# Consolidating the TensorE queue's semaphore waits in a hand-synchronised attention and FFN block

A Trainium2 kernel in raw Bass, reviewed for correctness before it was run.

## The reference

~~~python
import numpy as np
import jax
import jax.numpy as jnp
def _softmax(x, axis=-1):
    return jax.nn.softmax(x, axis=axis)
def _gelu(x):
    return jax.nn.gelu(x, approximate=True)
def _silu(x):
    return jax.nn.silu(x)
def _sigmoid(x):
    return jax.nn.sigmoid(x)
def _layernorm(x, axis=-1, eps=1e-05):
    m = jnp.mean(x, axis=axis, keepdims=True)
    v = jnp.var(x, axis=axis, keepdims=True)
    return (x - m) / jnp.sqrt(v + eps)
def _scatter_add(tgt, idx, src, axis=0):
    return tgt.at[idx].add(src)
def _segment_sum(src, seg, n):
    return jax.ops.segment_sum(src, seg, n)
kernel_name = 'mk_conv_preact_d1_conv_nhwc768_r4_1a7e5a'
def setup_inputs(seed: int=0):
    np.random.seed(seed)
    _w = jnp.asarray
    def _rec_inputs():
        import jax
        import jax.numpy as jnp
        _gk = jax.random.key(seed)
        x = -0.0005963 + 1.001 * jax.random.normal(jax.random.fold_in(_gk, 1), (2, 16, 32, 192), jnp.float32)
        return x
    x = _rec_inputs()
    def _L0_conv_setup():
        import jax, jax.numpy as jnp
        import numpy as np
        D_MODEL = 192
        N_HEADS = 12
        HEAD_DIM = D_MODEL // N_HEADS
        FFN_DIM = 768
        MAX_WAVELENGTH = 10000.0
        ROPE_PERCENT = 0.5
        NORM_EPS = 1e-05
        def _layernorm(x, g, b):
            mu = jnp.mean(x, axis=-1, keepdims=True)
            var = jnp.mean(jnp.square(x - mu), axis=-1, keepdims=True)
            return (x - mu) * jax.lax.rsqrt(var + NORM_EPS) * g + b
        def _apply_p_rope(x, positions):
            half = HEAD_DIM // 2
            rope_angles = int(ROPE_PERCENT * HEAD_DIM) // 2
            fraction = 2.0 * jnp.arange(rope_angles, dtype=jnp.float32) / HEAD_DIM
            timescale = jnp.concatenate([MAX_WAVELENGTH ** fraction, jnp.full((half - rope_angles,), jnp.inf, dtype=jnp.float32)])
            angles = positions[:, None].astype(jnp.float32) / timescale[None, :]
            sin = jnp.sin(angles)[None, None]
            cos = jnp.cos(angles)[None, None]
            x1, x2 = jnp.split(x, 2, axis=-1)
            return jnp.concatenate([x1 * cos - x2 * sin, x2 * cos + x1 * sin], axis=-1)
        def _forward(hidden_state, wq, bq, wk, bk, wv, bv, wo, bo, attn_biases, ln1_g, ln1_b, ln3_g, ln3_b, w1, b1, w2, b2):
            B, C, S, D = hidden_state.shape
            T = C * S
            flat = hidden_state.reshape(B, T, D)
            ni = _layernorm(flat, ln1_g, ln1_b)
            scaling = HEAD_DIM ** (-0.5)
            q = (ni @ wq + bq) * scaling
            k = ni @ wk + bk
            v = ni @ wv + bv
            to_heads = lambda t: t.reshape(B, T, N_HEADS, HEAD_DIM).transpose(0, 2, 1, 3)
            q, k, v = (to_heads(q), to_heads(k), to_heads(v))
            positions = jnp.arange(T)
            k = _apply_p_rope(k, positions)
            q = _apply_p_rope(q, positions)
            scores = jnp.einsum('bhtd,bhsd->bhts', q, k)
            variate_ids = positions // S
            same = (variate_ids[:, None] == variate_ids[None, :]).astype(scores.dtype)
            variate_bias = same[None, :, :] * attn_biases[:, 0][:, None, None] + (1.0 - same[None, :, :]) * attn_biases[:, 1][:, None, None]
            scores = scores + variate_bias[None]
            probs = jax.nn.softmax(scores, axis=-1)
            attn = jnp.einsum('bhts,bhsd->bhtd', probs, v)
            attn = attn.transpose(0, 2, 1, 3).reshape(B, T, D)
            attn = attn @ wo + bo
            flat = flat + attn
            ff_in = _layernorm(flat, ln3_g, ln3_b)
            ff = jax.nn.gelu(ff_in @ w1 + b1, approximate=False) @ w2 + b2
            flat = flat + ff
            return flat.reshape(B, C, S, D)
        key = jax.random.key(seed)
        ks = jax.random.split(key, 12)
        B, C, S = (2, 16, 32)
        init = lambda k, shape: jax.random.normal(k, shape, dtype=jnp.float32) * 0.02
        return {'hidden_state': jax.random.normal(ks[0], (B, C, S, D_MODEL), dtype=jnp.float32), 'wq': init(ks[1], (D_MODEL, D_MODEL)), 'bq': jnp.zeros((D_MODEL,), jnp.float32), 'wk': init(ks[2], (D_MODEL, D_MODEL)), 'bk': jnp.zeros((D_MODEL,), jnp.float32), 'wv': init(ks[3], (D_MODEL, D_MODEL)), 'bv': jnp.zeros((D_MODEL,), jnp.float32), 'wo': init(ks[4], (D_MODEL, D_MODEL)), 'bo': jnp.zeros((D_MODEL,), jnp.float32), 'attn_biases': init(ks[5], (N_HEADS, 2)), 'ln1_g': jnp.ones((D_MODEL,), jnp.float32), 'ln1_b': jnp.zeros((D_MODEL,), jnp.float32), 'ln3_g': jnp.ones((D_MODEL,), jnp.float32), 'ln3_b': jnp.zeros((D_MODEL,), jnp.float32), 'w1': init(ks[6], (D_MODEL, FFN_DIM)), 'b1': jnp.zeros((FFN_DIM,), jnp.float32), 'w2': init(ks[7], (FFN_DIM, D_MODEL)), 'b2': jnp.zeros((D_MODEL,), jnp.float32)}
    _L0_conv_all = _L0_conv_setup()
    _L0_conv_in = {k: v for k, v in _L0_conv_all.items() if k in ('wq', 'bq', 'wk', 'bk', 'wv', 'bv', 'wo', 'bo', 'attn_biases', 'ln1_g', 'ln1_b', 'ln3_g', 'ln3_b', 'w1', 'b1', 'w2', 'b2')}
    del _L0_conv_all
    return {'x': x, 'L0_conv_wq': _L0_conv_in['wq'], 'L0_conv_bq': _L0_conv_in['bq'], 'L0_conv_wk': _L0_conv_in['wk'], 'L0_conv_bk': _L0_conv_in['bk'], 'L0_conv_wv': _L0_conv_in['wv'], 'L0_conv_bv': _L0_conv_in['bv'], 'L0_conv_wo': _L0_conv_in['wo'], 'L0_conv_bo': _L0_conv_in['bo'], 'L0_conv_attn_biases': _L0_conv_in['attn_biases'], 'L0_conv_ln1_g': _L0_conv_in['ln1_g'], 'L0_conv_ln1_b': _L0_conv_in['ln1_b'], 'L0_conv_ln3_g': _L0_conv_in['ln3_g'], 'L0_conv_ln3_b': _L0_conv_in['ln3_b'], 'L0_conv_w1': _L0_conv_in['w1'], 'L0_conv_b1': _L0_conv_in['b1'], 'L0_conv_w2': _L0_conv_in['w2'], 'L0_conv_b2': _L0_conv_in['b2']}
def reference(x, L0_conv_wq, L0_conv_bq, L0_conv_wk, L0_conv_bk, L0_conv_wv, L0_conv_bv, L0_conv_wo, L0_conv_bo, L0_conv_attn_biases, L0_conv_ln1_g, L0_conv_ln1_b, L0_conv_ln3_g, L0_conv_ln3_b, L0_conv_w1, L0_conv_b1, L0_conv_w2, L0_conv_b2):
    import jax
    import jax.numpy as jnp
    def _L0_conv_ref(hidden_state, wq, bq, wk, bk, wv, bv, wo, bo, attn_biases, ln1_g, ln1_b, ln3_g, ln3_b, w1, b1, w2, b2):
        import jax, jax.numpy as jnp
        import numpy as np
        D_MODEL = 192
        N_HEADS = 12
        HEAD_DIM = D_MODEL // N_HEADS
        FFN_DIM = 768
        MAX_WAVELENGTH = 10000.0
        ROPE_PERCENT = 0.5
        NORM_EPS = 1e-05
        def _layernorm(x, g, b):
            mu = jnp.mean(x, axis=-1, keepdims=True)
            var = jnp.mean(jnp.square(x - mu), axis=-1, keepdims=True)
            return (x - mu) * jax.lax.rsqrt(var + NORM_EPS) * g + b
        def _apply_p_rope(x, positions):
            half = HEAD_DIM // 2
            rope_angles = int(ROPE_PERCENT * HEAD_DIM) // 2
            fraction = 2.0 * jnp.arange(rope_angles, dtype=jnp.float32) / HEAD_DIM
            timescale = jnp.concatenate([MAX_WAVELENGTH ** fraction, jnp.full((half - rope_angles,), jnp.inf, dtype=jnp.float32)])
            angles = positions[:, None].astype(jnp.float32) / timescale[None, :]
            sin = jnp.sin(angles)[None, None]
            cos = jnp.cos(angles)[None, None]
            x1, x2 = jnp.split(x, 2, axis=-1)
            return jnp.concatenate([x1 * cos - x2 * sin, x2 * cos + x1 * sin], axis=-1)
        def _forward(hidden_state, wq, bq, wk, bk, wv, bv, wo, bo, attn_biases, ln1_g, ln1_b, ln3_g, ln3_b, w1, b1, w2, b2):
            B, C, S, D = hidden_state.shape
            T = C * S
            flat = hidden_state.reshape(B, T, D)
            ni = _layernorm(flat, ln1_g, ln1_b)
            scaling = HEAD_DIM ** (-0.5)
            q = (ni @ wq + bq) * scaling
            k = ni @ wk + bk
            v = ni @ wv + bv
            to_heads = lambda t: t.reshape(B, T, N_HEADS, HEAD_DIM).transpose(0, 2, 1, 3)
            q, k, v = (to_heads(q), to_heads(k), to_heads(v))
            positions = jnp.arange(T)
            k = _apply_p_rope(k, positions)
            q = _apply_p_rope(q, positions)
            scores = jnp.einsum('bhtd,bhsd->bhts', q, k)
            variate_ids = positions // S
            same = (variate_ids[:, None] == variate_ids[None, :]).astype(scores.dtype)
            variate_bias = same[None, :, :] * attn_biases[:, 0][:, None, None] + (1.0 - same[None, :, :]) * attn_biases[:, 1][:, None, None]
            scores = scores + variate_bias[None]
            probs = jax.nn.softmax(scores, axis=-1)
            attn = jnp.einsum('bhts,bhsd->bhtd', probs, v)
            attn = attn.transpose(0, 2, 1, 3).reshape(B, T, D)
            attn = attn @ wo + bo
            flat = flat + attn
            ff_in = _layernorm(flat, ln3_g, ln3_b)
            ff = jax.nn.gelu(ff_in @ w1 + b1, approximate=False) @ w2 + b2
            flat = flat + ff
            return flat.reshape(B, C, S, D)
        return _forward(hidden_state, wq, bq, wk, bk, wv, bv, wo, bo, attn_biases, ln1_g, ln1_b, ln3_g, ln3_b, w1, b1, w2, b2)
    def _gn(v, G=32, eps=1e-05):
        B_, H_, W_, C_ = v.shape
        g = v.reshape(B_, H_, W_, G, C_ // G)
        m = jnp.mean(g, axis=(1, 2, 4), keepdims=True)
        s = jnp.var(g, axis=(1, 2, 4), keepdims=True)
        return ((g - m) / jnp.sqrt(s + eps)).reshape(v.shape)
    def _ln_c(v, eps=1e-06):
        m = jnp.mean(v, axis=-1, keepdims=True)
        s = jnp.var(v, axis=-1, keepdims=True)
        return (v - m) / jnp.sqrt(s + eps)
    def _ln_t(v, eps=1e-05):
        m = jnp.mean(v, axis=-1, keepdims=True)
        s = jnp.var(v, axis=-1, keepdims=True)
        return (v - m) / jnp.sqrt(s + eps)
    def _to_tokens(v):
        B_, H_, W_, C_ = v.shape
        return v.reshape(B_, H_ * W_, C_)
    def _from_tokens(t, like):
        return t.reshape(like.shape)
    x = x + _L0_conv_ref(_gn(x), L0_conv_wq, L0_conv_bq, L0_conv_wk, L0_conv_bk, L0_conv_wv, L0_conv_bv, L0_conv_wo, L0_conv_bo, L0_conv_attn_biases, L0_conv_ln1_g, L0_conv_ln1_b, L0_conv_ln3_g, L0_conv_ln3_b, L0_conv_w1, L0_conv_b1, L0_conv_w2, L0_conv_b2)
    return x
_drawn_inputs = setup_inputs
def setup_inputs(seed=0):
    import zlib
    import numpy as np
    out = dict(_drawn_inputs(seed))
    spreads = {'L0_conv_bq': (0.0, 0.8),
     'L0_conv_bk': (0.0, 0.8),
     'L0_conv_bv': (0.0, 0.598),
     'L0_conv_bo': (0.0, 0.369),
     'L0_conv_ln1_g': (1.0, 0.6),
     'L0_conv_ln1_b': (0.0, 0.8),
     'L0_conv_ln3_g': (1.0, 0.6),
     'L0_conv_ln3_b': (0.0, 2.0),
     'L0_conv_b1': (0.0, 0.557),
     'L0_conv_b2': (0.0, 0.331)}
    factors = {'L0_conv_wq': 8.0,
     'L0_conv_wk': 8.0,
     'L0_conv_wv': 8.0,
     'L0_conv_wo': 3.995,
     'L0_conv_attn_biases': 42.727}
    for name, (base, spread) in spreads.items():
        noise = np.random.default_rng([zlib.crc32(name.encode()), seed]).standard_normal(out[name].shape)
        drawn = base * np.exp(spread * noise) if base else spread * noise
        out[name] = jnp.asarray(drawn.astype(out[name].dtype))
    for name, factor in factors.items():
        out[name] = (out[name] * factor).astype(out[name].dtype)
    return out
~~~

## The kernel before

This version passed the check below.

Parts that the change does not touch are left out, as marked.

~~~python
import concourse.bass as bass
from concourse import mybir
from contextlib import ExitStack
fp32 = mybir.dt.float32
fp32r = mybir.dt.float32r
int32 = mybir.dt.int32
ALU = mybir.AluOpType
ACT = mybir.ActivationFunctionType
AX = mybir.AxisListType
P = 128
B, C, S, D = 2, 16, 32, 192
T = C * S
NT = T // P
NH, HD = 12, 16
F = 768
NF = F // P
GROUPS, GW = 32, D // 32
GJ = 4
NG = NH // GJ
EPS = 1e-5
KA, KB = P, D - P
DQK = 2 * D
ROW_BIAS, ROW_MAX, ROWS = 64, 98, 100
VW = 32
COL = {}
# ... lines 26 to 29 left out
NSMALL = _at
NW = 3 * D + D + F
NWS = 3 * D + F
NROW = 3 * D + D + D
NPROB = 12
PER = GJ * NT
EXP_LAG = 24
WORK_BANKS, EXP_BANKS, MAX_BANKS = (0, 1), (2, 3, 4), (5, 6, 7)
def schedule():
# ... lines 39 to 49 left out
    for k in range(B * units):
# ... lines 51 to 58 left out
        if u % PER == PER - 1 and k < B * units - 1:
            put(EXP_LAG + k + 5, ("tr_o", b, u // PER))
    fill = [(1, ("stack", 0, 4)), (2, ("stack", 0, 5)), (3, ("stack", 0, 6)), (4, ("stack", 0, 7)),
            (3, ("proj", 0, NT)), (6, ("proj", 0, NT + 1)), (14, ("wsplit", 0, 1)), (0, ("scale", 1, 0)),
            (16, ("norm1", 1, 0)), (17, ("norm1", 1, 1)), (16, ("low1", 1, 0)), (17, ("low1", 1, 1)),
            (36, ("proj", 1, NT)), (39, ("proj", 1, NT + 1))]
    fill += [(7 + t, ("stats1", 1, t)) for t in range(NT)] + [(12 + t, ("z1", 1, t)) for t in range(NT)]
    fill += [(19 + 2 * n, ("proj", 1, n)) for n in range(NT)] + [(29 + 2 * n, ("tr_qk", 1, n)) for n in range(NG)]
    done = EXP_LAG + units
    fill += [(done + 16, ("tr_attn", 0, 0)), (done + 18, ("tr_attn", 0, 1)), (done + 21, ("out", 0, 0)),
# ... lines 69 to 73 left out
    middle = sorted(((k, step) for k in slots for step in slots[k]), key=lambda at: at[0])
    up0, up1 = ([("up", b, n) for n in range(NF)] for b in range(B))
    tail = (up0[:2] + [("tr_o", B - 1, NG - 1)] + up0[2:3] + [("tr_attn", 1, c) for c in range(2)] + up0[3:5]
            + [("out", 1, n) for n in range(2)] + up0[5:] + [("stats3", 1, t) for t in range(NT)]
            + [("z3", 1, t) for t in range(NT)] + [("down", 0, n) for n in range(2)]
            + [("norm3", 1, 0), ("norm3", 1, 1), ("low3", 1, 0), ("low3", 1, 1)] + up1 + [("down", 1, n) for n in range(2)])
    return head, middle, tail
HEAD, SLOTS, TAIL = schedule()
MIDDLE = [step for _, step in SLOTS]
STEPS = HEAD + MIDDLE + TAIL
GROUP_LIST = [(b, g) for b in range(B) for g in range(NG)]
FILLING = ("wbias", "gn", "norm1", "norm3", "proj", "tr_qk", "stack", "maxrow", "pv", "tr_o", "tr_attn", "out", "up", "down")
def banks():
# ... lines 87 to 89 left out
    for at, step in enumerate(STEPS):
        kind, b, i = step
        if step == MIDDLE[0]:
            free = WORK_BANKS + EXP_BANKS
            given |= {k: last.get(k) for k in MAX_BANKS}
        elif step == ("exp", 0, 0):
            free = WORK_BANKS[1:]
            given |= {k: last.get(k) for k in EXP_BANKS}
        elif at == after_max + 1:
            free = free + MAX_BANKS
        elif step == TAIL[0]:
            free = tuple(range(8))
        if kind not in FILLING:
            continue
        if kind == "pv" and i % PER:
            for table in (bank, turn):
                table[step] = table[(kind, b, i - 1)]
            continue
        if kind == "pv":
            group = NG * b + i // PER
            k = WORK_BANKS[group % 2]
            free = WORK_BANKS[(group + 1) % 2:][:1] + tuple(f for f in free if f not in WORK_BANKS)
        else:
            k = free[n % len(free)]
# ... lines 114 to 119 left out
BANK, TURN, BEFORE, GIVEN, AFTER_MAX = banks()
LATER = {"act": {"norm1": 1, "tr_qk": 1, "maxrow": 1, "pv": 1, "tr_attn": 1, "norm3": 1, "stack": 1},
         "dve": {"proj": 1, "tr_qk": 2, "low1": 2, "low3": 2, "tr_o": 2, "out": 2}}
SLOT_OF = {step: k for k, step in SLOTS}
NEXT = {before: step for step, before in BEFORE.items()}
# ... lines 125 to 131 left out
LOAD_AFTER = {}
for _b, _h in ((_b, _h) for _b in range(B) for _h in range(NH) if _b or _h >= GJ):
    _need = [("tr_qk", _b, _h // GJ)]
    if _b:
        _need.append(("exp", 0, PER * (_h // GJ) + PER - GJ + _h % GJ))
    LOAD_AFTER.setdefault(max(_need, key=STEPS.index), []).append((_b, _h))
NTH = {}
for _s in STEPS:
    NTH[_s] = 1 + sum(1 for t in NTH if t[0] == _s[0])
for _s in STEPS:
    if _s[0] == "pv":
        NTH[_s] = NG * _s[1] + _s[2] // PER + 1
def build(nc, x, small, wa, wb, w2, rows, keyrows, out):
    ctx = ExitStack()
    with ctx:
        def sb(name, shape, dt=fp32):
            return ctx.enter_context(nc.sbuf_tensor(name, shape, dt))
        def sem(name):
            return ctx.enter_context(nc.semaphore(name))
# ... lines 151 to 158 left out
        wb_l = sb("wb_l", [P, NWS], fp32r)
        w2_sb = sb("w2_sb", [P, NF, D])
        rows_sb = sb("rows_sb", [P, NROW])
        keyrows_sb = sb("keyrows_sb", [P, T])
# ... lines 163 to 181 left out
        o_sb = keyrows_sb
        b1_sb = sb("b1_sb", [P, NF])
        sq = sb("sq", [P, GROUPS])
        rec = sb("rec", [P, NT, GJ])
        spare = qk_sb[:, :, :, :].rearrange("p t h d -> p (t h d)").rearrange("p (a t c) -> p a t c", a=2, t=NT)
        attn, flat = spare[:, 0], spare[:, 1]
        hid_sb = sb("hid_sb", [P, B, NF, T])
        sel = n3[0:2]
        stat_g = sb("stat_g", [P, 2, GROUPS])
# ... lines 191 to 197 left out
        ps = [ctx.enter_context(nc.psum_tensor(f"bank{i}", [P, T], fp32))[:, :] for i in range(8)]
        scr = nc.dram_tensor("qk_scratch", (B, NG, 2 * GJ, 3 * HD, T), fp32, kind="Internal").ap()
# ... lines 200 to 202 left out
        w_in = sem("w_in")
        w2_in = sem("w2_in")
        rows_in = sem("rows_in")
        filled = [sem(f"filled{i}") for i in range(8)]
# ... lines 207 to 215 left out
        z_ok = sem("z_ok")
        n1h_ok = sem("n1h_ok")
        n1l_ok = sem("n1l_ok")
        n3h_ok = sem("n3h_ok")
        n3l_ok = sem("n3l_ok")
        at_ok = sem("at_ok")
        wh_ok = [sem(f"wh_ok{i}") for i in range(2)]
        wl_ok = [sem(f"wl_ok{i}") for i in range(2)]
        w_scaled = sem("w_scaled")
        wbias_ok = sem("wbias_ok")
# ... lines 226 to 229 left out
        h_ok = sem("h_ok")
        l_ok = sem("l_ok")
        scr_ok = [sem(f"scr_ok{c}") for c in range(3)]
        st_ok = [sem(f"st_ok{h}") for h in range(NH)]
        st_const = sem("st_const")
        st_bias = sem("st_bias")
        coef_ok = sem("coef_ok")
        max_filled = sem("max_filled")
        max_ok = sem("max_ok")
        split_ok = sem("split_ok")
        mrow_ok = sem("mrow_ok")
        st_max = [sem(f"st_max{g}") for g in range(NG)]
        exp_filled = sem("exp_filled")
        exp_ok = sem("exp_ok")
        o_ok = sem("o_ok")
        attn_ok = sem("attn_ok")
        flat_ok = sem("flat_ok")
        ybo_ok = sem("ybo_ok")
        xb2_ok = sem("xb2_ok")
        res_ok = sem("res_ok")
        hid_ok = sem("hid_ok")
        out_ok = sem("out_ok")
        stored = sem("stored")
        pool_v_ok = sem("pool_v_ok")
        rot_ok = [sem(f"rot_ok{e}") for e in range(2)]
        sel_ok = sem("sel_ok")
        stacked = sem("stacked")
        pv_used = sem("pv_used")
        dve_chain = sem("dve_chain")
        block = ctx.enter_context(nc.Block())
        read = {"wbias": wbias_ok, "norm1": n1l_ok, "tr_attn": at_ok, "norm3": n3l_ok, "proj": proj_ok, "tr_qk": l_ok, "stack": stacked,
                "maxrow": mrow_ok, "pv": o_ok, "tr_o": attn_ok, "out": flat_ok, "up": hid_ok, "down": out_ok}
        def wait_read(eng, step):
            kind, b, n = step
# ... lines 264 to 267 left out
        def wait_filled(eng, step):
            eng.wait_ge(filled[BANK[step]], TURN[step])
        def col(name, rows_=slice(None)):
            return small_sb[rows_, COL[name][0]:COL[name][1]]
        def view(ap, *dims):
            return bass.AP(tensor=ap.tensor, offset=ap.offset, ap=[list(ap.ap[0]), *[list(d) for d in dims]])
        def work(step):
            return ps[BANK[step]]
        WRITES = 48
        ROPES = ([(0, 1), (0, 3)], [(0, 0), (0, 2)] + [(1, t) for t in range(NT)])
# ... lines 278 to 295 left out
        def wait_stacks(eng, b, h):
            if b == 0 and h < GJ:
                eng.wait_ge(stacked, 2 * (h + 1))
            else:
                eng.wait_ge(st_ok[h], 32 * (b + (h >= GJ)))
        def wait_pv(eng, i):
            g, u = divmod(i, PER)
            if u == PER - 1:
                wait_filled(eng, ("pv", g // NG, PER * (g % NG) + u))
            else:
                eng.wait_ge(pv_used, (PER - 1) * g + u + 1)
        PIECES = ((0, 3 * D, 0, col("g1")), (4 * D, 4 * D + F, 3 * D, col("g3")))
        def weights_low(eng, which):
            lo, hi, at, gain = PIECES[which]
            for w, high, dst, c in ((wa_sb, wa_h, wa_l, 0), (wb_sb, wb_h, wb_l, 1)):
                eng.wait_ge(wh_ok[which], c + 1)
                eng.scalar_tensor_tensor(out=dst[:, at:at + hi - lo], in0=w[:, lo:hi], scalar=gain[:, c:c + 1],
                                         in1=high[:, at:at + hi - lo].bitcast(fp32),
                                         op0=ALU.mult, op1=ALU.subtract).then_inc(wl_ok[which], 1)
        def scale(eng, b):
            eng.wait_ge(squared, b + 1)
# ... lines 317 to 320 left out
        def _(sp):
# ... lines 322 to 329 left out
            sp.dma_start(keyrows_sb[ROW_BIAS:ROWS, :], keyrows).then_inc(key_in, 16)
            sp.dma_start(w2_sb[:], w2).then_inc(w2_in, 16)
            sp.wait_ge(key_in, 16)
            sp.dma_start(k_st[ROW_BIAS:ROWS, :, :].bitcast(fp32),
                         view(keyrows_sb[ROW_BIAS:ROWS, :], [0, NH], [1, T])).then_inc(st_const, 16)
            def load_head(b, h):
                sp.wait_ge(scr_ok[h // GJ], WRITES * (b + (h >= GJ)))
                if b:
                    sp.wait_ge(exp_ok, PER * (h // GJ) + PER - GJ + h % GJ + 1)
                for st, at, step_, start in ((q_st, h % GJ, 0, 1), (k_st, GJ + h % GJ, 1, 0)):
                    src = scr[b, h // GJ, at, HD * start:HD * (start + 1), :]
                    src = bass.AP(tensor=src.tensor, offset=src.offset, ap=[[step_ * HD * T, 2], [T, 2 * HD], [1, T]])
                    sp.dma_start(st[0:ROW_BIAS, h, :].bitcast(fp32), src).then_inc(st_ok[h], 16)
            for step in STEPS:
                kind, b, n = step
                if kind == "tr_qk" and (b or n):
                    for src, ok, row, first in ((qk_h, h_ok, 1, 0), (qk_l, l_ok, 2, 0), (qk_l, l_ok, 0, GJ)):
                        sp.wait_ge(ok, NG * b + n + 1)
                        sp.dma_start(scr[b, n, first:, HD * row:HD * (row + 1), :],
                                     src[HD * first:P, n, :].bitcast(fp32)).then_inc(scr_ok[n], 16)
                for lb, lh in LOAD_AFTER.get(step, []):
                    load_head(lb, lh)
                if kind == "maxrow":
                    sp.wait_ge(mrow_ok, NG * b + n + 1)
                    for part in range(2):
                        dst = q_st[ROW_MAX + part:ROW_MAX + part + 1, GJ * n:GJ * (n + 1), :].bitcast(fp32)
                        sp.dma_start(dst, maxrow[GJ * part:GJ * (part + 1), :].bitcast(fp32)).then_inc(st_max[n], 16)
                if kind == "down":
                    sp.wait_ge(out_ok, 2 * b + n + 1)
# ... lines 359 to 361 left out
        def _(pool):
# ... lines 363 to 368 left out
            for part in range(2):
                pool.memset(sel[part][:].bitcast(fp32), 0.0).then_inc(sel_ok, 1)
            pool.wait_ge(sel_ok, 2)
            pool.wait_ge(small_in, 16)
            for part, k, first, apart, times in ((0, 0, 0, 2, 2), (1, 0, 1, 2, 2), (0, 1, 1, 1, 2), (1, 1, 0, 3, 2)):
                dst = view(sel[part][:, 64 * k + HD * first:], [2 * 64, GJ], [HD * apart, times], [1, HD])
                src = view(col("ident")[:, GJ * HD * k:], [HD, GJ], [0, times], [1, HD])
                pool.tensor_copy(dst, src).then_inc(sel_ok, 1)
            def rsqrt(dst, var, n):
                v = pool_v[:, 0:n]
# ... lines 379 to 382 left out
            for step in STEPS:
# ... lines 384 to 390 left out
                if step == ("wsplit", 0, 1):
                    lo, hi, at, gain = PIECES[1]
                    pool.wait_ge(wbias_ok, 3)
                    for c, (w, high, dst) in enumerate(((wa_sb, wa_h, wa_l), (wb_sb, wb_h, wb_l))):
                        pool.wait_ge(wh_ok[1], c + 1)
                        pool.tensor_scalar(w[:, lo:hi], w[:, lo:hi], gain[:, c:c + 1], None, ALU.mult)\
                            .then_inc(w_scaled, 1)
                        pool.wait_ge(w_scaled, c + 1)
                        pool.tensor_tensor(dst[:, at:at + hi - lo], w[:, lo:hi], high[:, at:at + hi - lo].bitcast(fp32),
                                           ALU.subtract).then_inc(wl_ok[1], 1)
                if kind == "proj" and (b, n) in ROPES[1]:
                    rope(pool, 1, b, n)
                if kind in ("stats1", "stats3") and n == NT - 1:
                    pool.wait_ge(stats_ok, b + 1 + (B if kind == "stats3" else 0))
                    rsqrt(rstd[:], mv[:, :, 1], NT)
                    rstds += 1
                if step in (("norm1", 1, 1), ("tr_qk", 1, NG - 1)):
                    b = int(kind == "tr_qk")
                    pool.wait_ge(centred, b + 1)
# ... lines 410 to 413 left out
                    pool.tensor_tensor(y_sb[:, b], y_sb[:, b], bor, ALU.add).then_inc(ybo_ok, 1)
                if kind == "z3" and n == 0:
                    pool.wait_ge(flat_ok, 2 * b + 2)
                    pool.wait_ge(xb2_ok, b + 1)
                    pool.tensor_tensor(x_sb[:, b], flat, x_sb[:, b], ALU.add).then_inc(res_ok, 1)
        @block.scalar
        def _(act):
            act.dma_start(small_sb[:], small).then_inc(small_in, 16)
            def weights_high(which):
                act.wait_ge(small_in, 16)
                lo, hi, at, gain = PIECES[which]
                for w, dst, c in ((wa_sb, wa_h, 0), (wb_sb, wb_h, 1)):
                    act.activation(dst[:, at:at + hi - lo], w[:, lo:hi], ACT.Copy, scale=gain[:, c:c + 1])\
                       .then_inc(wh_ok[which], 1)
            act.wait_ge(const_ok, 1)
            act.activation(sq[:, 0:1], mean_w[:, 0:1], ACT.Sqrt).then_inc(std_ok, 1)
            exps = 0
            for step in order("act"):
# ... lines 432 to 437 left out
                if step == ("var", 0, 0):
# ... lines 439 to 442 left out
                    weights_high(0)
                bias_heads = range(GJ) if step == ("wbias", 0, 2) else range(GJ + 2 * n, GJ + 2 * n + 2) if kind == "proj" and b == 0 and n < NT else ()
                if bias_heads:
                    act.wait_ge(coef_ok, 1)
                    act.wait_ge(key_in, 16)
                    for h in bias_heads:
                        act.activation(q_st[ROW_BIAS:ROW_MAX, h, :], keyrows_sb[ROW_BIAS:ROW_MAX, :], ACT.Copy,
                                       scale=coef[ROW_BIAS:ROW_MAX, 3, h:h + 1]).then_inc(st_bias, 1)
                if step == ("wsplit", 0, 1):
                    weights_high(1)
                if kind in ("norm1", "norm3"):
                    wait_filled(act, step)
                    if b:
                        wait_filled(act, ("proj", 0, NT + 1) if kind == "norm1" else ("up", 0, NF - 1))
                    elif kind == "norm3":
                        wait_filled(act, ("stack", 0, 2 * GJ - 1))
                    m, dst = ((KA, (n1, n3)[kind == "norm3"][0]), (KB, (n1, n3)[kind == "norm3"][2]))[n]
                    act.activation(dst[0:m, :], work(step)[0:m, :], ACT.Copy)\
                       .then_inc(n1h_ok if kind == "norm1" else n3h_ok, 1)
                if kind == "tr_qk":
                    wait_filled(act, step)
                    if b and n:
                        act.wait_ge(scr_ok[n], WRITES)
                    elif b:
# ... lines 467 to 472 left out
                if kind == "maxrow":
                    wait_filled(act, step)
                    if NTH[step] > 1:
                        pb, pg = GROUP_LIST[NTH[step] - 2]
                        act.wait_ge(st_max[pg], 32 * (pb + 1))
                    act.activation(maxrow[:], work(step)[0:2 * GJ, :], ACT.Copy).then_inc(mrow_ok, 1)
                if kind == "exp":
                    if exps >= NPROB:
                        wait_pv(act, exps - NPROB)
                    act.wait_ge(exp_filled, exps + 1)
                    act.activation(probs[:, exps % NPROB, :], ps[EXP_BANKS[exps % len(EXP_BANKS)]], ACT.Exp).then_inc(exp_ok, 1)
                    exps += 1
                if kind == "pv" and n % PER == PER - 1:
                    wait_filled(act, step)
                    if NTH[step] > 1:
                        wait_filled(act, ("tr_o", *GROUP_LIST[NTH[step] - 2]))
                    act.wait_ge(st_const, 16)
                    act.activation(o_sb[:], work(step), ACT.Copy).then_inc(o_ok, 1)
                if kind == "tr_attn":
                    wait_filled(act, step)
                    if b:
                        wait_filled(act, ("out", 0, 1))
                    m, dst = ((KA, at_a), (KB, at_b))[n]
                    act.wait_ge(wl_ok[0], 2)
                    act.wait_ge(wbias_ok, 2)
                    act.activation(dst, work(step)[0:m, :], ACT.Copy).then_inc(at_ok, 1)
                if kind == "up":
                    wait_filled(act, step)
                    act.wait_ge(wbias_ok, 3)
                    act.activation(hid_sb[:, b, n, :], work(step), ACT.Gelu, bias=b1_sb[:, n:n + 1]).then_inc(hid_ok, 1)
        @block.tensor
        def _(pe):
            ident = col("ident")
            def turn(step, src, m, ok=None, count=0):
                for t in range(NT):
                    if ok is rope_ok:
                        pe.wait_ge(rope_ok[t], count + 1)
                    elif ok is not None:
                        pe.wait_ge(ok, count + t + 1)
                    mm = pe.transpose(work(step)[0:m, P * t:P * (t + 1)], src(t), ident)
                return mm
            def contract(dst, left, right):
                pairs = ((0, 0), (0, 1), (1, 0), (2, 2), (2, 3))
                for k, (i, j) in enumerate(pairs):
                    mm = pe.matmul(dst, left(i), right(j), start=(k == 0), stop=(k == len(pairs) - 1))
                return mm
            def weights(lo, hi):
                return lambda j: (wa_h, wa_l, wb_h, wb_l)[j][:, lo:hi]
            def tile(t):
                return slice(P * t, P * (t + 1))
            pe.wait_ge(const_ok, 1)
            maxs = exps = 0
            for step in STEPS:
                kind, b, n = step
                if kind in FILLING:
                    if BEFORE.get(step):
                        wait_read(pe, BEFORE[step])
                    if step in AFTER_MAX and BANK[step] in EXP_BANKS + MAX_BANKS:
                        pe.wait_ge(exp_ok if BANK[step] in EXP_BANKS else max_ok, NT * NH * B)
                    w = work(step)
                if kind == "wbias":
                    pe.wait_ge(small_in, 16)
                    pe.wait_ge(w_in, 48)
                    parts = ((0, wa_sb, KA), (1, wb_sb, KB))
                    lo, hi = ((0, DQK), (DQK, 3 * D), (0, 0))[n]
                    for c, wt, m in parts if n < 2 else ():
                        mm = pe.matmul(w[:, 0:hi - lo], view(col("c1", slice(0, m))[:, c:c + 1], [0, P]),
                                       wt[0:m, lo:hi], start=(c == 0), stop=(c == 1))
                    for j in range(NF if n == 2 else 0):
                        for c, wt, m in parts:
                            mm = pe.matmul(w[:, j:j + 1], wt[0:m, 4 * D + P * j:4 * D + P * (j + 1)],
                                           col("c3", slice(0, m))[:, c:c + 1], start=(c == 0), stop=(c == 1))
                if kind == "gn":
                    pe.wait_ge(summed, 2 * b + n + 1)
                    mm = pe.matmul(w[:, 0:GROUPS], mean_w[:], sums[:], start=True, stop=True)
                if kind in ("norm1", "norm3"):
                    if n == 0:
                        pe.wait_ge(small_in, 16)
                    lo, hi = ((0, KA), (KA, D))[n]
                    mm = turn(step, lambda t: z_sb[:, t, lo:hi], hi - lo, z_ok, NT * (b + (B if kind == "norm3" else 0)))
                if kind == "proj":
                    pe.wait_ge(n1h_ok, 2 * b + 2)
                    pe.wait_ge(n1l_ok, 2 * b + 2)
                    pe.wait_ge(wh_ok[0], 2)
                    pe.wait_ge(wl_ok[0], 2)
                    if n < NT:
                        mm = contract(w[:, 0:DQK], lambda i: n1[i][:, tile(n)], weights(0, DQK))
                    else:
                        for k in range(2):
                            mm = contract(w[:, D * k:D * (k + 1)], lambda i: n1[i][:, tile(2 * (n - NT) + k)],
                                          weights(DQK, 3 * D))
                if kind == "stack":
                    pe.wait_ge(sel_ok, 6)
                    pe.wait_ge(l_ok, 1)
                    for part, src in enumerate((qk_h, qk_l)):
                        mm = pe.matmul(w[0:ROW_BIAS, :], sel[part][:, 64 * n:64 * (n + 1)], src[:, 0, :],
                                       start=(part == 0), stop=(part == 1))
                if kind == "tr_qk":
                    mm = turn(step, lambda t: view(qk_sb[:, t, 2 * GJ * n, :], [1, P]), P, rope_ok, b)
                if kind == "maxrow":
                    pe.wait_ge(split_ok, NTH[step])
                    mm = turn(step, lambda t: negmax_p[:, t].rearrange("p a j -> p (a j)"), 2 * GJ)
                if kind == "max":
                    h, t = divmod(n, NT)
                    wait_stacks(pe, b, h)
                    pe.wait_ge(st_const, 16)
                    pe.wait_ge(st_bias, h + 1)
                    bank = MAX_BANKS[maxs % len(MAX_BANKS)]
                    if maxs >= len(MAX_BANKS):
                        pe.wait_ge(max_ok, maxs + 1 - len(MAX_BANKS))
                    elif GIVEN[bank]:
                        wait_read(pe, GIVEN[bank])
                    pe.matmul(ps[bank], q_st[0:ROW_MAX, h, tile(t)], k_st[0:ROW_MAX, h, :],
                              start=True, stop=True).then_inc(max_filled, 1)
                    maxs += 1
                if kind == "exp":
                    t, h = n % PER // GJ, n // PER * GJ + n % GJ
                    pe.wait_ge(st_max[h // GJ], 32 * (b + 1))
                    bank = EXP_BANKS[exps % len(EXP_BANKS)]
                    if exps >= len(EXP_BANKS):
                        pe.wait_ge(exp_ok, exps + 1 - len(EXP_BANKS))
                    elif GIVEN[bank]:
                        wait_read(pe, GIVEN[bank])
                    pe.matmul(ps[bank], k_st[0:ROWS, h, tile(t)], q_st[0:ROWS, h, :],
                              start=True, stop=True).then_inc(exp_filled, 1)
                    exps += 1
                if kind == "pv":
                    t, j = divmod(n % PER, GJ)
                    i = NH * NT * b + n
                    if n % PER == 0:
                        pe.wait_ge(proj_ok, (NT + 2) * (b + 1))
                    pe.wait_ge(exp_ok, i + 1)
                    mm = pe.matmul(w[VW * j:VW * (j + 1), :], v_sb[:, b, t, n // PER * GJ + j, :], probs[:, i % NPROB, :],
                                   start=(t == 0), stop=(t == NT - 1), tile_position=(0, VW * j))
                if kind == "tr_o":
                    pe.wait_ge(o_ok, NTH[step])
                    mm = turn(step, lambda t: o_sb[:, tile(t)], P)
                if kind == "tr_attn":
                    pe.wait_ge(attn_ok, NG * (b + 1))
                    lo, hi = ((0, KA), (KA, D))[n]
                    mm = turn(step, lambda t: attn[:, t, lo:hi], hi - lo)
                if kind == "out":
                    pe.wait_ge(at_ok, 2 * (b + 1))
                    for k in range(2):
                        pe.matmul(w[:, D * k:D * (k + 1)], at_a[:, tile(2 * n + k)], wa_sb[:, 3 * D:4 * D],
                                  start=True, stop=False)
                        mm = pe.matmul(w[:, D * k:D * (k + 1)], at_b[:, tile(2 * n + k)], wb_sb[0:KB, 3 * D:4 * D],
                                       start=False, stop=True)
                if kind == "up":
                    pe.wait_ge(n3h_ok, 2 * (b + 1))
                    pe.wait_ge(n3l_ok, 2 * (b + 1))
                    pe.wait_ge(wh_ok[1], 2)
                    pe.wait_ge(wl_ok[1], 2)
                    lo = 3 * D + P * n
                    pairs = ((0, 0), (1, 0), (0, 1), (2, 2), (3, 2))
                    for k, (i, j) in enumerate(pairs):
                        mm = pe.matmul(w, weights(lo, lo + P)(i), n3[j][:], start=(k == 0), stop=(k == len(pairs) - 1))
                if kind == "down":
                    pe.wait_ge(w2_in, 16)
                    pe.wait_ge(hid_ok, NF * (b + 1))
                    for k in range(2):
                        for f in range(NF):
                            mm = pe.matmul(w[:, D * k:D * (k + 1)], hid_sb[:, b, f, tile(2 * n + k)], w2_sb[:, f, :],
                                           start=(f == 0), stop=(f == NF - 1))
                if kind == "pv" and n % PER < PER - 1:
                    mm.then_inc(pv_used, 1)
                elif kind in FILLING:
                    mm.then_inc(filled[BANK[step]], 1)
        @block.vector
        def _(dve):
            links = [0]
            def link(ins):
                links[0] += 1
                ins.then_inc(dve_chain, 1)
                dve.wait_ge(dve_chain, links[0])
            def sum_groups(src, count):
                dve.wait_ge(*count)
                dve.tensor_reduce(sums[:], view(src, [GW, GROUPS], [D, NT], [1, GW]), AX.XY, ALU.add).then_inc(summed, 1)
            def stats(src, t):
                dve.bn_stats(stat[:, t, :], src[:, t, :]).then_inc(dve_chain, 1)
                links[0] += 1
                if t == NT - 1:
                    dve.wait_ge(dve_chain, links[0])
                    for k in range(NT):
                        dve.bn_aggr(mv[:, k, :], stat[:, k, :])\
                           .then_inc(*((stats_ok, 1) if k == NT - 1 else (dve_chain, 1)))
                    links[0] += NT - 1
            def normed(src, t, count):
                dve.wait_ge(rstd_ok, count)
                dve.tensor_scalar(z_sb[:, t, :], src[:, t, :], mv[:, t, 0:1], rstd[:, t:t + 1],
                                  ALU.subtract, ALU.mult).then_inc(z_ok, 1)
            def coefficients():
                dve.wait_ge(small_in, 16)
                r = slice(ROW_BIAS, ROW_MAX)
                link(dve.tensor_scalar(coef[r, 0, :], col("ab0", r), col("ca", r), None, ALU.mult))
                link(dve.scalar_tensor_tensor(out=coef[r, 1, :], in0=col("ab1", r), scalar=col("cb", r),
                                              in1=coef[r, 0, :], op0=ALU.mult, op1=ALU.add))
                link(dve.tensor_copy(coef[r, 2, :].bitcast(fp32r), coef[r, 1, :]))
                link(dve.tensor_scalar(coef[r, 0, :], coef[r, 2, :], col("low", r), None, ALU.mult))
                dve.tensor_tensor(coef[r, 3, :], coef[r, 1, :], coef[r, 0, :], ALU.subtract).then_inc(coef_ok, 1)
            maxs = 0
            for step in order("dve"):
                kind, b, n = step
                if kind == "sum" and n == 0:
                    if b:
                        wait_filled(dve, ("gn", 0, 1))
                    sum_groups(x_sb[:, b], (x_in[b], 16))
                if kind == "centre":
# ... lines 681 to 684 left out
                    if b == 0:
                        coefficients()
                if kind == "sum" and n == 1:
                    wait_filled(dve, ("gn", b, 0))
                    sum_groups(squares[:], (squared, b + 1))
# ... lines 690 to 705 left out
                if kind == "stats1":
                    dve.wait_ge(gn_ok, b + 1)
                    stats(y_sb[:, b], n)
                if kind == "wbias" and n == 0:
                    dve.wait_ge(rows_in, 16)
                    wait_filled(dve, step)
                    dve.tensor_tensor(rows_sb[:, 0:DQK], rows_sb[:, 0:DQK], work(step)[:, 0:DQK], ALU.add)\
                       .then_inc(wbias_ok, 1)
                if kind == "wbias" and n == 2:
                    wait_filled(dve, step)
                    dve.tensor_tensor(b1_sb[:], col("b1"), work(step)[:, 0:NF], ALU.add).then_inc(wbias_ok, 1)
                if kind == "wbias" and n == 1:
                    wait_filled(dve, step)
                    dve.tensor_tensor(rows_sb[:, DQK:3 * D], rows_sb[:, DQK:3 * D], work(step)[:, 0:D], ALU.add)\
# ... lines 720 to 722 left out
                if kind in ("low1", "low3"):
                    full = work((kind.replace("low", "norm"), b, n))
                    dve.wait_ge(n1h_ok if kind == "low1" else n3h_ok, 2 * b + n + 1)
                    dst = n1 if kind == "low1" else n3
                    if n == 0:
                        ins = dve.tensor_tensor(dst[1][:], full, dst[0][:].bitcast(fp32), ALU.subtract)
                    else:
                        ins = dve.tensor_tensor(dst[2][KB:P, :], full[0:KB, :], dst[2][0:KB, :].bitcast(fp32),
                                                ALU.subtract)
                    ins.then_inc(n1l_ok if kind == "low1" else n3l_ok, 1)
                if kind == "z1":
                    if b:
# ... lines 735 to 759 left out
                if kind == "tr_qk":
                    dve.wait_ge(h_ok, NG * b + n + 1)
                    if b and n:
                        dve.wait_ge(scr_ok[n], WRITES)
                    elif b:
                        wait_filled(dve, ("stack", 0, 2 * GJ - 1))
                    dve.scalar_tensor_tensor(out=qk_l[:, n, :], in0=work(step), scalar=col("qscale"),
                                             in1=qk_h[:, n, :].bitcast(fp32), op0=ALU.mult, op1=ALU.subtract)\
                       .then_inc(l_ok, 1)
                if kind == "max":
                    h, t = divmod(n, NT)
                    if n % (GJ * NT) == 0 and maxs:
                        dve.wait_ge(split_ok, NG * b + h // GJ)
                    maxs += 1
                    dve.wait_ge(max_filled, maxs)
                    dve.tensor_reduce(negmax[:, t, h % GJ:h % GJ + 1], ps[MAX_BANKS[(maxs - 1) % len(MAX_BANKS)]], AX.X, ALU.max,
                                      negate=True).then_inc(max_ok, 1)
                if kind == "split":
                    dve.wait_ge(max_ok, maxs)
                    if NTH[step] > 1:
                        wait_filled(dve, ("maxrow", *GROUP_LIST[NTH[step] - 2]))
# ... lines 781 to 783 left out
                if kind == "tr_o":
                    wait_filled(dve, step)
                    if n == 0:
                        wait_filled(dve, ("tr_attn", 0, 1) if b else ("tr_qk", 1, NG - 1))
                    link(dve.reciprocal(rec[:], view(work(step)[:, HD:HD + 1], [P, NT], [VW, GJ])))
                    dve.tensor_tensor(view(attn[:, :, 64 * n:64 * (n + 1)], [D, NT], [HD, GJ], [1, HD]),
                                      view(work(step), [P, NT], [VW, GJ], [1, HD]),
                                      view(rec[:], [GJ, NT], [1, GJ], [0, HD]), ALU.mult).then_inc(attn_ok, 1)
                if kind == "out":
                    wait_filled(dve, step)
                    dve.wait_ge(ybo_ok, b + 1)
                    if b and n == 0:
                        dve.wait_ge(res_ok, b)
                    dve.tensor_tensor(flat[:, 2 * n:2 * n + 2, :], view(work(step), [D, 2], [1, D]),
# ... lines 798 to 805 left out
def kernel(**inputs):
# ... lines 807 to 811 left out
    def chunks(v):
        a = np.zeros((P, 2), f)
        a[:, 0] = v[:KA]
        a[:, 1] = np.tile(v[KA:], 2)
# ... lines 816 to 823 left out
    small = np.concatenate([
        np.eye(P, dtype=f), table["cos"], table["sin"], table["nsin"], chunks(p["ln1_g"]), chunks(p["ln1_b"]),
        chunks(p["ln3_g"]), chunks(p["ln3_b"]), p["b1"].reshape(NF, P).T,
        np.where(row < GJ * HD, f(HD ** -0.5), f(1))[:, None], low.astype(f)[:, None],
        np.where(is_b1, 0, 1).astype(f)[:, None], np.where(is_b1, 1, -1).astype(f)[:, None],
        np.broadcast_to(p["attn_biases"][:, 0], (P, NH)), np.broadcast_to(p["attn_biases"][:, 1], (P, NH))], axis=1)
    def turns(q, k):
        both = np.stack([a.reshape(-1, NG, GJ * HD) for a in (q, k)], axis=2)
        return both.reshape(*q.shape[:-1], 2 * D)
    w = np.concatenate([turns(p["wq"], p["wk"]), p["wv"], p["wo"], p["w1"]], axis=1)
    onehot = (np.arange(C)[:, None] == np.arange(T)[None, :] // S).astype(f)
    arrays = {
        "x": p["x"], "small": small, "wa": w[:KA], "wb": w[KA:],
        "w2": p["w2"].reshape(NF, P, D).transpose(1, 0, 2),
        "rows": np.concatenate([turns(p["bq"], p["bk"]), p["bv"], p["bo"], p["b2"]]),
        "keyrows": np.concatenate([onehot, onehot, np.ones((ROWS - ROW_BIAS - 2 * C, T), f)]),
# ... lines 840 to 842 left out
    args = [nc.dram_tensor(k, v.shape, fp32, kind="ExternalInput").ap() for k, v in arrays.items()]
    out = nc.dram_tensor("out_0", (B, C, S, D), fp32, kind="ExternalOutput").ap()
# ... lines 845 to 847 left out
~~~

## The change

The TensorE stream repeats many waits that an earlier wait on the same in-order queue already covers. The change keeps one wait per phase: at the first step of each projection, stack, head, score group, output or FFN pass. It drops waits on the "high" halves where the "low" half already depends on them. The four probability-times-value matmuls of one key tile share a single wait on the last of their four exponentials, and the waits that reclaim score banks happen once per bank.

~~~diff
--- before.py
+++ after.py
@@ -521,14 +521,16 @@
             def tile(t):
                 return slice(P * t, P * (t + 1))
             pe.wait_ge(const_ok, 1)
             maxs = exps = 0
+            taken_back = []
             for step in STEPS:
                 kind, b, n = step
                 if kind in FILLING:
                     if BEFORE.get(step):
                         wait_read(pe, BEFORE[step])
-                    if step in AFTER_MAX and BANK[step] in EXP_BANKS + MAX_BANKS:
+                    if step in AFTER_MAX and BANK[step] in EXP_BANKS + MAX_BANKS and not BANK[step] in taken_back:
+                        taken_back.append(BANK[step])
                         pe.wait_ge(exp_ok if BANK[step] in EXP_BANKS else max_ok, NT * NH * B)
                     w = work(step)
                 if kind == "wbias":
                     pe.wait_ge(small_in, 16)
@@ -550,21 +552,21 @@
                         pe.wait_ge(small_in, 16)
                     lo, hi = ((0, KA), (KA, D))[n]
                     mm = turn(step, lambda t: z_sb[:, t, lo:hi], hi - lo, z_ok, NT * (b + (B if kind == "norm3" else 0)))
                 if kind == "proj":
-                    pe.wait_ge(n1h_ok, 2 * b + 2)
-                    pe.wait_ge(n1l_ok, 2 * b + 2)
-                    pe.wait_ge(wh_ok[0], 2)
-                    pe.wait_ge(wl_ok[0], 2)
+                    if n == 0:
+                        pe.wait_ge(n1l_ok, 2 * b + 2)
+                        pe.wait_ge(wl_ok[0], 2)
                     if n < NT:
                         mm = contract(w[:, 0:DQK], lambda i: n1[i][:, tile(n)], weights(0, DQK))
                     else:
                         for k in range(2):
                             mm = contract(w[:, D * k:D * (k + 1)], lambda i: n1[i][:, tile(2 * (n - NT) + k)],
                                           weights(DQK, 3 * D))
                 if kind == "stack":
-                    pe.wait_ge(sel_ok, 6)
-                    pe.wait_ge(l_ok, 1)
+                    if n == 0:
+                        pe.wait_ge(sel_ok, 6)
+                        pe.wait_ge(l_ok, 1)
                     for part, src in enumerate((qk_h, qk_l)):
                         mm = pe.matmul(w[0:ROW_BIAS, :], sel[part][:, 64 * n:64 * (n + 1)], src[:, 0, :],
                                        start=(part == 0), stop=(part == 1))
                 if kind == "tr_qk":
@@ -573,11 +575,14 @@
                     pe.wait_ge(split_ok, NTH[step])
                     mm = turn(step, lambda t: negmax_p[:, t].rearrange("p a j -> p (a j)"), 2 * GJ)
                 if kind == "max":
                     h, t = divmod(n, NT)
-                    wait_stacks(pe, b, h)
-                    pe.wait_ge(st_const, 16)
-                    pe.wait_ge(st_bias, h + 1)
+                    if t == 0:
+                        wait_stacks(pe, b, h)
+                        if b == 0:
+                            pe.wait_ge(st_bias, h + 1)
+                        if maxs == 0:
+                            pe.wait_ge(st_const, 16)
                     bank = MAX_BANKS[maxs % len(MAX_BANKS)]
                     if maxs >= len(MAX_BANKS):
                         pe.wait_ge(max_ok, maxs + 1 - len(MAX_BANKS))
                     elif GIVEN[bank]:
@@ -586,9 +591,10 @@
                               start=True, stop=True).then_inc(max_filled, 1)
                     maxs += 1
                 if kind == "exp":
                     t, h = n % PER // GJ, n // PER * GJ + n % GJ
-                    pe.wait_ge(st_max[h // GJ], 32 * (b + 1))
+                    if n % PER == 0:
+                        pe.wait_ge(st_max[h // GJ], 32 * (b + 1))
                     bank = EXP_BANKS[exps % len(EXP_BANKS)]
                     if exps >= len(EXP_BANKS):
                         pe.wait_ge(exp_ok, exps + 1 - len(EXP_BANKS))
                     elif GIVEN[bank]:
@@ -600,37 +606,40 @@
                     t, j = divmod(n % PER, GJ)
                     i = NH * NT * b + n
                     if n % PER == 0:
                         pe.wait_ge(proj_ok, (NT + 2) * (b + 1))
-                    pe.wait_ge(exp_ok, i + 1)
+                    if j == 0:
+                        pe.wait_ge(exp_ok, i + GJ)
                     mm = pe.matmul(w[VW * j:VW * (j + 1), :], v_sb[:, b, t, n // PER * GJ + j, :], probs[:, i % NPROB, :],
                                    start=(t == 0), stop=(t == NT - 1), tile_position=(0, VW * j))
                 if kind == "tr_o":
                     pe.wait_ge(o_ok, NTH[step])
                     mm = turn(step, lambda t: o_sb[:, tile(t)], P)
                 if kind == "tr_attn":
-                    pe.wait_ge(attn_ok, NG * (b + 1))
+                    if n == 0:
+                        pe.wait_ge(attn_ok, NG * (b + 1))
                     lo, hi = ((0, KA), (KA, D))[n]
                     mm = turn(step, lambda t: attn[:, t, lo:hi], hi - lo)
                 if kind == "out":
-                    pe.wait_ge(at_ok, 2 * (b + 1))
+                    if n == 0:
+                        pe.wait_ge(at_ok, 2 * (b + 1))
                     for k in range(2):
                         pe.matmul(w[:, D * k:D * (k + 1)], at_a[:, tile(2 * n + k)], wa_sb[:, 3 * D:4 * D],
                                   start=True, stop=False)
                         mm = pe.matmul(w[:, D * k:D * (k + 1)], at_b[:, tile(2 * n + k)], wb_sb[0:KB, 3 * D:4 * D],
                                        start=False, stop=True)
                 if kind == "up":
-                    pe.wait_ge(n3h_ok, 2 * (b + 1))
-                    pe.wait_ge(n3l_ok, 2 * (b + 1))
-                    pe.wait_ge(wh_ok[1], 2)
-                    pe.wait_ge(wl_ok[1], 2)
+                    if n == 0:
+                        pe.wait_ge(n3l_ok, 2 * (b + 1))
+                        pe.wait_ge(wl_ok[1], 2)
                     lo = 3 * D + P * n
                     pairs = ((0, 0), (1, 0), (0, 1), (2, 2), (3, 2))
                     for k, (i, j) in enumerate(pairs):
                         mm = pe.matmul(w, weights(lo, lo + P)(i), n3[j][:], start=(k == 0), stop=(k == len(pairs) - 1))
                 if kind == "down":
-                    pe.wait_ge(w2_in, 16)
-                    pe.wait_ge(hid_ok, NF * (b + 1))
+                    if n == 0:
+                        pe.wait_ge(w2_in, 16)
+                        pe.wait_ge(hid_ok, NF * (b + 1))
                     for k in range(2):
                         for f in range(NF):
                             mm = pe.matmul(w[:, D * k:D * (k + 1)], hid_sb[:, b, f, tile(2 * n + k)], w2_sb[:, f, :],
                                            start=(f == 0), stop=(f == NF - 1))
~~~

## The check

The check is the build for the chip, then a run in the instruction-level simulator with its race detector on. The run must end, and the outputs must be finite and agree with the reference within bounds. The ways it can end:

A. it passes
B. a data race: two accesses to the same memory (SBUF, PSUM or DRAM) that nothing orders, a PSUM bank conflict among them
C. a semaphore race: a wait that different increments can meet, or an increment or clear that is not ordered with a wait and can change what the wait sees
D. deadlock or hang: instructions wait on each other for ever, whether the build finds the cycle, the simulator stops, or the run times out
E. NaN or inf turns up in an output or on the way
F. wrong values: finite, but they differ from the reference by more than the check allows
G. a read of memory that was never written or still holds another tile's data, or an access out of bounds
H. the build refuses the kernel: no space, an operand or instruction that the hardware rules do not allow, or a check of the builder such as low-precision accumulation
I. the chip stops the program with an error

## The review, before the run

The edit touches only waits in the `@block.tensor` stream. No address, shape, dtype, bank or increment changes. A dropped wait is safe if an earlier wait on this queue reached the same count, or if a kept wait implies it through another engine. A moved wait must not name work queued behind it.

**`pv` (least trusted).** This is the only wait made stronger. `exp_ok >= i + 1` on every step becomes `exp_ok >= i + GJ` at `j == 0`.
- Data: at j=0, n is a multiple of 4, so the wait covers probabilities i to i+3, which are what j=0..3 read. The largest target is 92+4=96, equal to the 96 exponentials.
- Deadlock: `exp` i+3 must come before `pv` i in STEPS, because TensorE itself issues that score matmul. The lines that place `pv` are left out. If each `pv` trailed its own `exp` by three slots or fewer, with `pv` queued first in its slot, TensorE would wait on its own later matmul.
- Evidence for groups of four: four column tiles `tile_position=(0, VW * j)` that pay only when adjacent, a ring `NPROB = 12` of three groups of four, and `tr_o` at `EXP_LAG + k + 5`, after the group's last `exp`. With groups issued after their fourth `exp`, the wait looks backwards.
- Ring: ScalarE's `exp` i+3 waits for `pv` i-9, already issued. The i+3 score matmul waits for `exp_ok >= i+1`, also earlier. No cycle follows.

**`proj`.** `low1` waits for `n1h_ok >= 2*b + n + 1` before incrementing `n1l_ok`, so `n1l_ok >= 2b+2` implies both high halves. `weights_low` waits for `wh_ok[which] >= c+1` before each increment, so `wl_ok[0] >= 2` implies `wh_ok[0] >= 2`. The V steps for b=0 are in slots 3 and 6, after the head. For b=1, n=0..3 are in slots 19 to 25 and V in 36 and 39. The n=0 step comes first.

**Transitive ordering.** The passing version already relied on it. `stack` reads `qk_h` with only `l_ok` waited for, and `l_ok` comes from a VectorE step that waited for `h_ok`.

**`up`.** `low3` waits for `n3h_ok` in the same way. GpSimd waits for `wh_ok[1] >= c+1` before each `wl_ok[1]` increment. The tail issues `up0[:2]` first and n ascending.

**`stack`.** Steps 4 to 7 are in slots 1 to 4. Steps 0 to 3 belong to heads 0 and 1, needed from slot 0, so step 0 precedes them. `sel_ok >= 6` and `l_ok >= 1` stay satisfied.

**`max`.** n is `h*NT + t`, so t=0 leads each head. Both `wait_stacks` targets depend only on b and h. `st_bias` is 1 to 12 over b=0; ScalarE writes those rows once for all 12 heads, so b=1 needs no new wait. `st_const` has one DMA, worth 16.

**`exp`.** `h // GJ` equals `n // PER`, so all 16 steps of a group named the same `st_max` count: 32 for b=0, 64 for b=1. The first step covers the rest.

**Bank reclaim.** `taken_back` keeps the first wait per score bank, still for 96 on `exp_ok` or `max_ok`. Later reuse is guarded by `wait_read(pe, BEFORE[step])`, which is unchanged. No new PSUM conflict appears.

**`tr_attn`, `out`, `down`.** Counts are `attn_ok` 3 and 6, `at_ok` 2 and 4, `hid_ok` 6 and 12. The visible schedule puts n=0 first for both `tr_attn` passes, `out` for b=1 and `down`. The `out` step for b=0, n=1 is in a hidden line but naturally follows slot done+21.

**Reuse by other engines.** `load_head` still waits for the last b=0 exponential of its head before overwriting `q_st` and `k_st`. ScalarE still waits for `("proj", 0, NT + 1)` before rewriting `n1`. TensorE's knowledge at each increment is no weaker than before.

**Numerics and uninitialised reads.** The operands and accumulation order are unchanged.

Chances: A 80%, B 4%, C 2%, D 11%, E 0.5%, F 1%, G 1%, H 0.3%, I 0.2%.

Forecast: A.

## The result

The version passed the check.

## Which parts matter

Each of these was run through the same check:

- the change without its part at lines 530 to 557 (from `if step in AFTER_MAX and BANK[step] in EXP_BANKS + MAX_BANKS:`) of the kernel before: passed the check
- the change without its part at lines 565 to 579 (from `pe.wait_ge(sel_ok, 6)`) of the kernel before: passed the check
- the change without its part at lines 622 to 632 (from `pe.wait_ge(n3h_ok, 2 * (b + 1))`) of the kernel before: passed the check

## Why

The edit removes, moves or raises waits in the `@block.tensor` stream and changes nothing else. A removed wait is safe in two cases. The queue may already have waited for the same count, or a wait that it keeps may imply it through another engine.

**`pv`.** `pe.wait_ge(exp_ok, i + 1)` became `pe.wait_ge(exp_ok, i + GJ)` under `if j == 0:`.
- `exp` and `pv` count steps in the same order, key tile first and head within the group second. So j=0..3 read exactly probabilities i to i+3.
- The last group starts at i=92 and waits for 96, which is `NT * NH * B`.
- Score matmul i+3 is issued by this same queue, so it must stand before `pv` i in STEPS. The lines that place `pv` are left out. The passing run settles it, because the opposite order would have hung.
- ScalarE's `exp` i+3 waits through `wait_pv` for `pv` i-9, which is already issued.
- Slips: `i + GJ` on every j asks for 97 to 99 in the last group and hangs. `i + 1` kept at j=0 leaves j=1..3 with no wait of their own before they read `probs`. Neither was run.

**`proj` and `up`.** `low1` waits for `n1h_ok` at `2 * b + n + 1`, so `n1l_ok >= 2 * b + 2` means both high halves are written. `low3` does the same. `weights_low` and the GpSimd `wsplit` step each wait for the `wh_ok` count before raising `wl_ok`. Dropping the low wait instead has no such cover: `n1h_ok` says nothing about the VectorE write of `n1[1]`. That was not run.

**`max`.** `wait_stacks` depends on `b` and `h` alone, so one wait at `t == 0` covers a head. `st_bias` reaches 12 during b=0: 4 heads after `wbias`, then 2 for each of four `proj` steps. Nothing shown rewrites those rows for b=1. Moving `st_bias` under `maxs == 0`, beside `st_const`, would leave heads 1 to 11 with no wait of their own for the ScalarE writes of their bias rows. That was not run.

**Score banks.** Nothing shown clears `exp_ok` or `max_ok`, so one wait for 96 holds for the rest of the queue.
- EXP_BANKS return to the free list at `TAIL[0]`. By then the last `pv` group has already waited for 96, provided all `pv` steps lie in the middle section.
- For MAX_BANKS the reclaim wait can carry weight, because they are freed at `after_max + 1`, by its name right after the last `max` step.
- Appending to `taken_back` without the `step in AFTER_MAX` test would let a use before the scores mark a bank. Its reclaim wait would then vanish, and nothing in that branch would keep TensorE from writing a bank that VectorE is still reducing. That was not run.

**First-step waits.** `exp` named one `st_max` count, 32 or 64, for all 16 steps of a group. `up`, `tr_attn` and `down` visibly start at n=0, as does `out` for b=1. The first `proj` steps for b=0, the first `stack` steps and `out` for b=0, n=1 stand in lines left out.

The three runs, each with one part left out, also passed. Those parts were reclaim with `proj`, `stack` with `max`, and `up` with `down`. Their old and new waits are therefore both sufficient beside the rest of the change. No run isolates `pv`, `exp`, `tr_attn` or `out`; for those, the pass of the whole change is the evidence. None of the runs shows whether any time was saved.

## On a chip

The pass covers ordering and values in the simulator and leaves open whether fewer waits make the kernel faster, which nothing shown measures. The Trainium skill page "TensorE: Matmul & The Clock Gate" says that the engine can pull weight loads ahead of matmuls in flight, so fewer waits may change the overlap. By the code shown, the operands of the edited steps are still covered by a wait on the same queue, directly or through another engine's wait, but no chip run is shown.

## The review in hindsight

The forecast of A was right. The deciding step was to single out `pv` as the only wait made stronger, and to check it in two directions. For data, i+4 covers four probabilities and peaks at 96. For hangs, the score matmul must come first on the same queue, and the ring of 12 looks back to `pv` i-9.

The placement lines are left out, so the review inferred it from the column tiles, `NPROB = 12` and the slot of `tr_o`, and kept 11% for D. That was a fair weight, and the pass closed it.

The implications for `proj` and `up` were tied to the exact `wait_ge` lines in `low1`, `weights_low` and the GpSimd step, which is what makes them hold.

One small gap: for bank reclaim it said that `taken_back` "keeps the first wait per score bank" and that `wait_read` guards later reuse. The code shows more. After the scores, EXP_BANKS return at `TAIL[0]`, where the last `pv` wait already gives 96, so of the two the MAX_BANKS wait is the one that can matter.

## What to carry to other kernels

When waits on one in-order queue are thinned out, sort each edit into dropped, moved or strengthened. For a dropped wait, find the earlier wait on that queue that reaches the same count, or the other engine's own wait for it ahead of an increment that this queue still waits for. For a strengthened wait, check that any work of this queue that it depends on is issued before it, and that the highest count asked for does not exceed the total number of increments. For a first-step guard such as `n == 0`, check that this step really comes first in the issue order.
